# A change to a kernel

A Trainium2 kernel in raw Bass. Each change is traced through the code before it is run; then its result is given, and at the end why.

## The inputs

From the reference program:

~~~python
kernel_name = 'mk_perceiver_d1_seqx_r4_b5f8c8'
~~~

The reference program's inputs, by name, type and shape:

~~~text
x: float32 [64, 32, 256]
ctx_768: float32 [64, 257, 192]
L0_xattn_Wq: float32 [256, 256]
L0_xattn_bq: float32 [256]
L0_xattn_Wk: float32 [192, 256]
L0_xattn_bk: float32 [256]
L0_xattn_Wv: float32 [192, 256]
L0_xattn_bv: float32 [256]
L0_xattn_Wo: float32 [256, 256]
L0_xattn_bo: float32 [256]
L0_attn_W: float32 [256, 256]
L0_attn_proj: float32 [256]
L0_attn_concat_w: float32 [256, 512]
L0_attn_concat_b: float32 [256]
L0_ffn_Wg: float32 [8, 256]
L0_ffn_W1: float32 [8, 1024, 256]
L0_ffn_b1: float32 [8, 1024]
L0_ffn_Wo: float32 [256, 512]
L0_ffn_bo: float32 [256]
~~~

## The kernel

This version passes the check below. Parts that the changes do not touch are left out, as marked.

~~~python
from contextlib import ExitStack
import numpy as np
import concourse.bass as bass
from concourse import mybir
ALU = mybir.AluOpType
ACT = mybir.ActivationFunctionType
AX = mybir.AxisListType
F32 = mybir.dt.float32
F32R = mybir.dt.float32r
F16 = mybir.dt.float16
I32 = mybir.dt.int32
T, NQ, C, CK, NK = 64, 32, 256, 192, 257
NKP = 258
VH = 17
NT = T * NQ
NTILE = NT // 128
# ... lines 17 to 19 left out
E, HF = 8, 512
# ... lines 21 to 24 left out
C_ID = 0
# ... lines 26 to 31 left out
C_ONE = 498
# ... lines 33 to 35 left out
C_END = 659
# ... lines 37 to 59 left out
def head_order():
    j, half, hh, gl, dd = np.meshgrid(*(np.arange(n) for n in (2, 2, 2, 2, 16)), indexing="ij")
    return (half * 128 + (2 * j + gl) * 32 + hh * 16 + dd).reshape(-1)
def build(nc, d, out, vx_d, w1_d, y_d, g_d):
    ctx = ExitStack()
    with ctx:
        def sem(name):
            return ctx.enter_context(nc.semaphore(name))
# ... lines 68 to 73 left out
        def put(name, shape, dt=F32):
            size = 2 if dt == F16 else 4
            for n in shape[1:]:
                size *= n
            size = -(-size // 32) * 32
            at, end = top[0]
            assert at + size <= end, (name, at + size - end)
            top[0][0] += size
            return nc.alloc_sbuf_tensor_at(name, shape, dt, offset=at)
        area(0, 27)
        cst = put("cst", [128, C_END])
        xb = put("xb", [128, NTILE, C])
# ... lines 86 to 88 left out
        mv = put("mv", [128, NTILE, 2])
        rs = put("rs", [128, NTILE])
        epw = put("epw", [128, 2, NTILE])
        spare = put("spare", [128, 2, E])
        gl = put("gl", [128, NTILE, E])
        g8 = put("g8", [128, NTILE, E])
# ... lines 95 to 98 left out
        gs = put("gs", [128, 4, NTILE])
# ... lines 100 to 109 left out
        WgT = put("WgT", [128, 2, 32])
        ident = cst[:, C_ID:C_ID + 128]
# ... lines 112 to 220 left out
        with nc.Block() as block:
            @block.sync
            def _(sp):
# ... lines 224 to 228 left out
                sp.dma_start(cst[:, 0:C_MN], d["cst"][:, 0:C_MN]).then_inc(s_id, 16)
# ... lines 230 to 249 left out
                sp.dma_start(cst[:, C_MN:C_END], d["cst"][:, C_MN:C_END]).then_inc(s_c2, 16)
# ... lines 251 to 284 left out
                for j in range(3, NPAIR):
# ... lines 286 to 301 left out
                    if j == 3:
# ... lines 303 to 306 left out
                        sp.dma_start(WgT[:, :, :], d["WgT"].rearrange("(k p) n -> p k n", p=128)).then_inc(s_w2, 16)
# ... lines 308 to 318 left out
            def _(g):
# ... lines 320 to 324 left out
                def rstd(c):
# ... lines 326 to 329 left out
                    g.tensor_tensor(rs[:, k], mv[:, k, 1], epw[:, 0, k], ALU.add).then_inc(s_ep, 1)
                    g.wait_ge(s_ep, 3 + c)
                    g.tensor_tensor(rs[:, k], rs[:, k], epw[:, 1, k], ALU.pow).then_inc(s_rs, 1)
                    g.wait_ge(s_rs, c + 1)
                def wlow(n, h):
# ... lines 335 to 337 left out
                    g.tensor_tensor(lo[:, c], wA[:, n % 2, c], hi[:, c].bitcast(F32), ALU.subtract).then_inc(s_wsd, 1)
                    g.wait_ge(s_wsd, 2 * n + h + 1)
                rstd(0)
                def split(j, n):
# ... lines 342 to 354 left out
                    else:
                        g.wait_ge(s_lo, 2 * j + 1)
                        g.tensor_tensor(hA[64:128, b, 1, :, :], cx[64:128, b, 1, :, :],
                                        hA[64:128, b, 1, :, :].bitcast(F32), ALU.subtract).then_inc(s_lo, 1)
# ... lines 359 to 392 left out
                for i in range(T + 2):
# ... lines 394 to 408 left out
                    if i % 3 == 0 and 0 <= q < 2 * E:
                        g.wait_ge(w_h, q + 1)
                        g.tensor_tensor(whl[q % 2][:, 1, :], wst[q % 2][:, :], whl[q % 2][:, 0, :].bitcast(F32),
                                        ALU.subtract).then_inc(w_l, 1)
# ... lines 413 to 420 left out
                    if 49 <= i < 49 + NTILE:
                        m = i - 49
                        g.tensor_tensor(xb[:, m, :], xb[:, m, :], base[:, :], ALU.add).then_inc(s_xbb, 1)
                        g.wait_ge(s_xbb, m + 1)
            @block.vector
            def _(v):
                def stats(first, count):
                    for n in range(first, first + count):
                        v.bn_stats(st[:, n, :], xa[:, n, :]).then_inc(s_st, 1)
                    for n in range(first, first + count):
                        v.wait_ge(s_st, n + 1)
                        v.bn_aggr(mv[:, n, :], st[:, n, :]).then_inc(s_mv, 1)
# ... lines 433 to 436 left out
                def qevac(c):
                    for m in range(2):
                        v.wait_ge(s_q, 2 * c + m + 1)
                        v.tensor_scalar(qT[:, m, 512 * c:512 * c + 512], held("q", c, m)[:, :], bcol[:, m:m + 1], 0.25,
                                        ALU.add, ALU.mult).then_inc(s_qe, 1)
# ... lines 442 to 449 left out
                v.tensor_tensor(wL[:, :, :], wA[:, :, :], wH[:, :, :].bitcast(F32), ALU.subtract).then_inc(s_wl, 1)
# ... lines 451 to 457 left out
                def base_row():
                    v.wait_ge(s_c2, 16)
                    v.wait_ge(s_base, 1)
                    v.tensor_tensor(base[:, :], held("b")[:, 0:C], bcc[:, 0, :], ALU.add).then_inc(s_basee, 1)
# ... lines 462 to 478 left out
                def total(i):
# ... lines 480 to 483 left out
                    v.tensor_tensor(Os[:, i % 2, :, :].rearrange("p a b -> p (a b)"), pO[:, 0:4 * VH],
                                    tm[:, i % 2, :, :].rearrange("p a b -> p (a b)"), ALU.add).then_inc(s_oa, 1)
# ... lines 486 to 520 left out
            def _(a):
                def qchunk(c):
                    for k in range(2):
# ... lines 524 to 526 left out
                        a.activation(xnT[:, k, :], held("t", c, k)[:, :], ACT.Copy).then_inc(s_t0e, 1)
                def highs(j):
                    a.wait_ge(s_cx[j], 48)
                    for n in range(2):
                        a.activation(hA[:, j, n, :, :], cx[:, j, n, :, :], ACT.Copy).then_inc(s_hi, 1)
                a.wait_ge(s_fill, 1)
                a.activation(PT[:, 0, 1, 0, :], PT[:, 0, 0, 0, :], ACT.Copy).then_inc(s_fill, 1)
# ... lines 534 to 544 left out
                a.activation(wH[:, :, :], wA[:, :, :], ACT.Copy).then_inc(s_wh, 1)
# ... lines 546 to 571 left out
                for i in range(-1, T + 1):
# ... lines 573 to 588 left out
                    if i % 3 == 2 and 0 <= q < 2 * E:
# ... lines 590 to 592 left out
                        a.activation(whl[q % 2][:, 0, :], wst[q % 2][:, :], ACT.Copy).then_inc(w_h, 1)
                    if i in (9, 11, 29):
                        n = (9, 11, 29).index(i)
                        a.wait_ge([s_w2, s_w2, s_ws][n], [48, 48, 16][n])
                        a.activation(whalves(n)[0], wA[:, n % 2, :], ACT.Copy).then_inc(s_wsh, 1)
            @block.tensor
            def _(t):
# ... lines 600 to 605 left out
                def take(*key):
                    n = spot[key]
                    if n >= 3:
                        _, s, val = uses[n - 3]
                        t.wait_ge(s, val)
                    return B[4 + n % 3]
# ... lines 612 to 632 left out
                def kproj(i, m):
                    b = take("k", i, m)
# ... lines 635 to 638 left out
                def vproj(i):
                    b = take("v", i)
# ... lines 641 to 645 left out
                def scores(i):
# ... lines 647 to 650 left out
                    for g in range(4):
                        r = slice(32 * g, 32 * g + 32)
                        for m in range(2):
                            mm = t.matmul(B[g][64 * m:64 * m + 64, 0:NKP], QF[r, i % 2, m, :], kT[r, i % 2, m, :],
                                          start=True, stop=True, skip_group_check=True)
                        if g % 2:
                            mm.then_inc(s_s, 1)
                def transp(i, p):
                    b = take("p", i, p)
                    t.wait_ge(s_ex, 4 * i + 2 * p + 2)
                    for gg in range(2):
                        for c in range(2):
                            o = 256 * gg + 128 * c
                            mm = t.transpose(b[:, o:o + 128], Pm[:, i % 2, 2 * p + gg, 128 * c:128 * c + 128], ident)
                    mm.then_inc(s_t, 1)
                def weigh(i):
# ... lines 667 to 670 left out
                    for p in range(2):
                        t.wait_ge(s_pte[p], i + 1)
                        for gg in range(2):
                            g = 2 * p + gg
                            for c in range(2):
                                for h in range(4):
                                    r = slice(32 * h, 32 * h + 32)
                                    mm = t.matmul(pO[r, VH * g:VH * g + VH], PT[:, i % 2, p, 2 * gg + c, r],
                                                  Vs[:, i % 4, c, 4 * (h // 2) + g, h % 2, :], start=first,
                                                  stop=(c == 1), skip_group_check=True)
                                first = False
                    mm.then_inc(s_o, 1)
                def busy(n):
                    for _ in range(n):
                        t.matmul(B[0][:, :], cst[:, C_ONE:C_ONE + 128], cst[:, 0:512], start=True, stop=True,
                                 skip_group_check=True)
# ... lines 687 to 691 left out
                b = take("x")
# ... lines 693 to 697 left out
                def base_row():
                    t.wait_ge(s_c2, 16)
                    t.wait_ge(s_w3, 16 * 2)
                    b = take("b")
                    for k in range(2):
                        mm = t.matmul(b[:, 0:C], bcol[:, 4 + k:5 + k].broadcast_to([128, 128]), Wo[:, k, :],
# ... lines 704 to 738 left out
        yn = put("yn", [128, 4, C])
        gh = put("gh", [128, 2, 512])
        area(167, 187)
        hp = put("hp", [128, 2, 512])
        xn = put("xn", [128, 4, C])
# ... lines 744 to 749 left out
        nb = put("nb", [128, 2, NTILE])
# ... lines 751 to 760 left out
        ms = put("ms", [128, E])
        th = put("th", [128, E, 16])
        tb16 = put("tb16", [128, E, 16])
        tb0 = put("tb0", [128, 1])
        sel = put("sel", [128, 40])
# ... lines 766 to 772 stand in the diff
        bb = put("bb", [128, E, 1024])
        u_y = sem("u_y")
        u_x = sem("u_x")
        u_st = sem("u_st")
        u_mv = sem("u_mv")
        u_r = sem("u_r")
        u_rs = sem("u_rs")
        u_xn = sem("u_xn")
# ... lines 781 to 798 left out
        u_b2 = sem("u_b2")
        u_x3 = sem("u_x3")
# ... lines 801 to 808 left out
        f_st = sem("f_st")
        f_mv = sem("f_mv")
        f_r = sem("f_r")
        f_rs = sem("f_rs")
        f_yn = sem("f_yn")
# ... lines 814 to 827 stand in the diff
        w_b = sem("w_b")
        w_o = sem("w_o")
        m01 = cst[:, C_M01:C_M01 + 1]
        m10 = cst[:, C_M01 + 1:C_M01 + 2]
        uses = [(("y", c, h), u_x, 2 * c + h + 1) for c in range(2) for h in range(2)]
        for k in range(6):
# ... lines 834 to 850 left out
            if 0 <= k - 2 < 4:
                uses += [(("t3", k - 2, h), f_hi, 2 * (k - 2) + h + 1) for h in range(2)]
            if 0 <= c < 4:
                uses += [(("at", c), u_ate, c + 1)]
            if 0 <= k - 2 < 4:
                uses += [(("g", k - 2), f_gl, k - 1)]
# ... lines 857 to 866 stand in the diff
            if c == 0:
                t.wait_ge(u_i16, 3)
            t.wait_ge(u_mk, c + 1)
            t.wait_ge(u_cs, c + 1)
            t.matmul(b[:, 0:40].rearrange("p (n e) -> p n e", e=E), O16[:, :],
                     csum[:, c, 0:E].unsqueeze(1).broadcast_to([128, 5, E]), start=True, stop=False,
                     skip_group_check=True)
            for n in range(1, 5):
                t.matmul(b[:, E * n:40].rearrange("p (n e) -> p n e", e=E), O16[:, :], Mk[:, k:k + 5 - n, 0:E],
                         start=False, stop=False, skip_group_check=True)
            t.matmul(b[:, 0:32].rearrange("p (n e) -> p n e", e=E), U16[:, :], Mk[:, k:k + 4, 0:E],
                     start=False, stop=True, skip_group_check=True).then_inc(u_r2, 1)
        def slots(t, c):
            for k in range(2):
                t.wait_ge(u_ab, 2 * c + k + 1)
                for j in range(4 * k, 4 * k + 4):
                    mm = t.matmul(pI[:, 0:128], Bv[:, j, :], A16[:, j, :], start=(c == 0 and j == 0),
                                  stop=(c == 3 and j == 7), skip_group_check=True)
            mm.then_inc(u_iv, 1)
        def positions(v, link, c, b):
            k = slice(4 * c, 4 * c + 4)
            v.wait_ge(u_r2, c + 1)
            v.tensor_tensor(pr[:, :, :, :], oh[:, :, k, :],
                            b[:, 0:32].rearrange("p (n e) -> p n e", e=E).unsqueeze(1).broadcast_to([128, 2, 4, E]),
                            ALU.mult).then_inc(u_rk, 1)
            v.wait_ge(u_rk, c + 1)
            link(v.tensor_reduce(pf[:, :, k], pr[:, :, :, :], AX.X, ALU.add))
            link(v.tensor_copy(p8[:, :, :], pf[:, :, k]))
            link(v.tensor_scalar(rq[:, 0, :, :], p8[:, :, :], 127, None, ALU.bitwise_and))
            link(v.tensor_scalar(rq[:, 1, :, :], p8[:, :, :], 7, None, ALU.logical_shift_right))
            link(v.tensor_copy(rf[:, :, :, :], rq[:, :, :, :]))
            link(v.tensor_tensor(T16[:, :, :], i16[:, 0:16].unsqueeze(1).broadcast_to([128, 8, 16]),
                                 rf[:, 1, :, :].rearrange("p k j -> p (k j)").unsqueeze(2).broadcast_to([128, 8, 16]),
                                 ALU.is_equal))
        def marks(v, c):
            if c:
                v.wait_ge(u_iv, c)
            for k in range(2):
                v.tensor_tensor(Bv[:, 4 * k:4 * k + 4, :].rearrange("p j (e t) -> p j e t", t=16),
                                oht[:, k, :, :].unsqueeze(3).broadcast_to([128, 4, E, 16]),
                                T16[:, 4 * k:4 * k + 4, :].unsqueeze(2).broadcast_to([128, 4, E, 16]), ALU.mult)
                v.tensor_tensor(A16[:, 4 * k:4 * k + 4, :], i16[:, :].unsqueeze(1).broadcast_to([128, 4, 128]),
                                rf[:, 0, k, :].unsqueeze(2).broadcast_to([128, 4, 128]), ALU.is_equal).then_inc(u_ab, 1)
        with nc.Block() as block:
            @block.sync
            def _(sp):
                sp.wait_ge(s_ote, T)
                def load_expert(e):
# ... lines 915 to 922 stand in the diff
                    sp.wait_ge(w_s[p], 512)
                def load_bias(e):
                    sp.dma_start(bb[:, e, :], bcast(d["b1"][e], 128)).then_inc(w_b, 16)
                sp.dma_start(c2[:, :], d["c2"]).then_inc(u_c2, 16)
                for e in range(5):
# ... lines 928 to 930 left out
                sp.wait_ge(u_y, 8)
                load_expert(5)
                for c in range(3):
                    store_y(c)
                sp.wait_ge(u_o, 8)
# ... lines 936 to 942 stand in the diff
            def _(t):
                t.wait_ge(s_ote, T)
                t.wait_ge(s_w2, 48)
                t.wait_ge(s_wsd, 6)
                def take(*key):
                    n = place[key]
                    if n >= 7:
                        _, s, val = uses[n - 7]
                        t.wait_ge(s, val)
                    return B[n % 7]
                def attended(c):
                    for h in range(2):
                        b = take("y", c, h)
                        for jj in range(2):
                            j = 4 * c + 2 * h + jj
                            for m in range(2):
                                mm = t.matmul(b[:, C * jj:C * jj + C], OT[:, m, 128 * j:128 * j + 128], Wo[:, m, :],
                                              start=(m == 0), stop=(m == 1))
                        mm.then_inc(u_y, 1)
                def hidden(c):
                    t.wait_ge(u_tl, 2 * c + 2)
                    for m in range(2):
                        b = take("h", c, m)
                        e = 0
                        for h in range(2):
                            s = slice(128 * m, 128 * m + 128)
# ... lines 969 to 972 left out
                def turned(c):
                    for h in range(2):
                        b = take("t", c, h)
                        for j in range(4):
                            if c == 0 and j < 2:
                                t.wait_ge(u_xv, j + 1)
                            else:
                                t.wait_ge(u_xn, 4 * c + j - 1)
                            mm = t.transpose(b[:, 128 * j:128 * j + 128], xn[:, j, 128 * h:128 * h + 128], ident)
                        mm.then_inc(u_t, 1)
                def logits(c):
                    b = take("s", c)
                    for h in range(2):
                        t.wait_ge(u_he, 2 * c + h + 1)
                        for r in range(2):
                            mm = t.matmul(b[64 * r:64 * r + 64, 0:256].rearrange("p (j s) -> p j s", s=64),
                                          bcol[:, 6 + h:7 + h].broadcast_to([128, 64]),
                                          hp[:, h, :].rearrange("p (j r s) -> p j r s", r=2, s=64)[:, :, r, :],
                                          start=(h == 0), stop=(h == 1), skip_group_check=True)
                    mm.then_inc(u_sc, 1)
                def products(c):
                    for h in range(2):
                        b = take("Y", c, h)
                        e = 0
                        for jj in range(2):
                            s = slice(256 * h + 128 * jj, 256 * h + 128 * jj + 128)
                            for i in range(2):
                                for x, w in ((xTh, 0), (xTh, 1), (xTl, 0)):
                                    mm = t.matmul(b[:, C * jj:C * jj + C], x[:, c % 2, i, s], WcR[:, w, i, C:2 * C],
                                                  start=(e == 0), stop=(e == 11), skip_group_check=True)
                                    e += 1
                        mm.then_inc(u_yp, 1)
                def direct(c):
                    for h in range(2):
                        b = take("ay", c, h)
                        e = 0
                        for jj in range(2):
                            s = slice(256 * h + 128 * jj, 256 * h + 128 * jj + 128)
                            for i in range(2):
                                for x, w in ((xTh, 0), (xTh, 1), (xTl, 0)):
                                    t.matmul(b[:, C * jj:C * jj + C], x[:, c % 2, i, s], WcR[:, w, i, 0:C],
                                             start=(e == 0), stop=False, skip_group_check=True)
                                    e += 1
                def crossed(c):
                    b = take("at", c)
                    t.wait_ge(u_a, 2 * c + 2)
                    for j in range(4):
                        mm = t.transpose(b[:, 128 * j:128 * j + 128], Ab[:, j, :], ident)
                    mm.then_inc(u_at, 1)
                def mixed(c):
                    t.wait_ge(u_ate, c + 1)
                    t.wait_ge(u_yb, 2 * c + 2)
                    for h in range(2):
                        b = bank("ay", c, h)
                        for jj in range(2):
                            j = 2 * h + jj
                            mm = t.matmul(b[:, C * jj:C * jj + C], AT[:, j, :], Yv[:, j, :],
# ... lines 1030 to 1060 stand in the diff
                                 skip_group_check=True)
                attended(0)
                attended(1)
                for k in range(6):
                    c = k - 1
# ... lines 1066 to 1077 left out
                    if 0 <= k - 3 < 2:
                        rank(t, k - 3, take("r", k - 3))
                    if 0 <= c < 4:
                        direct(c)
                    if k == 5:
                        take("idle")
                        t.wait_ge(u_z, 8)
                        busy(2)
                        t.wait_ge(f_mv, 16)
                        busy(1)
                        rank(t, 2, take("r", 2))
                    if 0 <= k - 2 < 4:
                        lifted(k - 2)
                    if 0 <= c < 4:
                        crossed(c)
                    if 0 <= k - 2 < 4:
# ... lines 1094 to 1101 stand in the diff
                cnt = [0]
                def link(ins):
                    cnt[0] += 1
                    ins.then_inc(u_ch, 1)
                    v.wait_ge(u_ch, cnt[0])
                def bc(ap):
                    return ap.unsqueeze(2).broadcast_to([128, 4, E])
                def first(c):
                    for h in range(2):
                        v.wait_ge(u_y, 2 * c + h + 1)
                        j = 4 * c + 2 * h
                        v.tensor_tensor(xb[:, j:j + 2, :], bank("y", c, h)[:, :].rearrange("p (a c) -> p a c", a=2),
                                        xb[:, j:j + 2, :], ALU.add).then_inc(u_x, 1)
                    for j in range(4):
                        v.wait_ge(u_x, 2 * c + j // 2 + 1)
                        v.bn_stats(st[:, 4 * c + j, :], xb[:, 4 * c + j, :]).then_inc(u_st, 1)
                    for j in range(4 * c, 4 * c + 4):
                        v.wait_ge(u_st, j + 1)
                        v.bn_aggr(mv[:, j, :], st[:, j, :]).then_inc(u_mv, 1)
                def lowered(c):
                    if c >= 2:
                        v.wait_ge(u_o, 2 * (c - 1))
                    for h in range(2):
                        v.wait_ge(u_te, 2 * c + h + 1)
                        v.tensor_tensor(xTl[:, c % 2, h, :], bank("t", c, h)[:, :], xTh[:, c % 2, h, :].bitcast(F32),
                                        ALU.subtract).then_inc(u_tl, 1)
                def normed():
                    v.wait_ge(u_r, 2)
# ... lines 1130 to 1154 stand in the diff
                        if c:
                            v.wait_ge(u_o, 2 * c)
                        v.tensor_tensor(Yv[:, 2 * h:2 * h + 2, :], bank("Y", c, h)[:, :].rearrange("p (a c) -> p a c", a=2),
                                        bcc[:, 1, :].unsqueeze(1).broadcast_to([128, 2, C]), ALU.add).then_inc(u_yb, 1)
                def masked(c):
# ... lines 1160 to 1162 left out
                    v.tensor_tensor(L[:, :, :], bank("s", c)[:, 0:256].rearrange("p (j s) -> p j s", s=64),
                                    cst[:, C_MN:C_MN + 64].unsqueeze(1).broadcast_to([128, 4, 64]), ALU.add
# ... lines 1165 to 1167 left out
                def weighted(c):
                    v.wait_ge(u_ex, 4 * c + 4)
                    link(v.reciprocal(sm[:, 2, :], sm[:, 1, :]))
                    v.wait_ge(u_az, 1)
                    if c:
                        v.wait_ge(u_at, c)
                    for h in range(2):
                        r = slice(64 * h, 64 * h + 64)
# ... lines 1176 to 1182 stand in the diff
                        v.scalar_tensor_tensor(out=xb[:, j:j + 2, :],
                                               in0=zs[:, h, :].rearrange("p (a c) -> p a c", a=2), scalar=m01,
                                               in1=xb[:, j:j + 2, :], op0=ALU.mult, op1=ALU.add).then_inc(u_x3, 1)
                    for j in range(4 * c, 4 * c + 4):
                        v.wait_ge(u_x3, j // 2 + 1)
                        v.bn_stats(st[:, j, :], xb[:, j, :]).then_inc(f_st, 1)
                    for j in range(4 * c, 4 * c + 4):
                        v.wait_ge(f_st, j + 1)
# ... lines 1191 to 1199 stand in the diff
                    for j in range(4 * c, 4 * c + 4):
                        v.wait_ge(f_gt, 8 * c + j - 4 * c + 1)
                        v.max_index(gi[:, j, :], g8[:, j, :], gl[:, j, :]).then_inc(f_gt, 1)
                def chosen(c):
                    k = slice(4 * c, 4 * c + 4)
                    v.wait_ge(f_gt, 8 * c + 8)
                    link(v.tensor_copy(gs[:, 0:2, k], gi[:, k, 0:2].rearrange("p n a -> p a n")))
                    iot = cst[:, C_IOTA:C_IOTA + 8].unsqueeze(1).broadcast_to([128, 4, E])
                    v.tensor_tensor(oh[:, 0, k, :], iot, bc(gs[:, 0, k]), ALU.is_equal)
                    link(v.tensor_tensor(oh[:, 1, k, :], iot, bc(gs[:, 1, k]), ALU.is_equal))
                    v.tensor_tensor(Mk[:, k, 0:E], oh[:, 0, k, :], oh[:, 1, k, :], ALU.add).then_inc(u_mk, 1)
                    v.wait_ge(u_mk, c + 1)
                    v.tensor_tensor(oht[:, :, :, :], oh[:, :, k, :],
                                    cst[:, C_TOK + 4 * c:C_TOK + 4 * c + 4].unsqueeze(1).unsqueeze(3)
                                    .broadcast_to([128, 2, 4, E]), ALU.mult)
                    if c < 3:
                        link(v.tensor_reduce(ms[:, :], Mk[:, k, 0:E].rearrange("p n e -> p e n"), AX.X, ALU.add))
                        v.tensor_tensor(csum[:, c + 1, 0:E], csum[:, c, 0:E], ms[:, :], ALU.add).then_inc(u_cs, 1)
                v.wait_ge(s_ote, T)
                v.wait_ge(s_w2, 48)
                v.wait_ge(s_xbb, NTILE)
                v.memset(csum[:, 0, :], 0.0).then_inc(u_cs, 1)
                v.tensor_copy(i16[:, :], cst[:, C_I128:C_I128 + 128]).then_inc(u_i16, 1)
                v.tensor_copy(U16[:, :], cst[:, C_U:C_U + 128]).then_inc(u_i16, 1)
                v.tensor_copy(O16[:, :], cst[:, C_ONE:C_ONE + 128]).then_inc(u_i16, 1)
# ... lines 1225 to 1227 left out
                first(1)
                for k in range(6):
                    if 0 <= k - 2 < 4:
                        third(k - 2)
                    if k < 4:
# ... lines 1233 to 1245 stand in the diff
                    if 0 <= k - 3:
# ... lines 1247 to 1254 stand in the diff
                        best(k - 2)
                        chosen(k - 2)
            @block.gpsimd
            def _(g):
                g.wait_ge(s_ote, T)
                g.memset(Ab[:, :, :], 0.0).then_inc(u_az, 1)
                def scales(n, c, moments, step, done):
                    k = slice(4 * c, 4 * c + 4)
                    g.wait_ge(moments, 4 * c + 4)
                    g.tensor_tensor(rs[:, k], mv[:, k, 1], epw[:, 0, k], ALU.add).then_inc(step, 1)
                    g.wait_ge(step, 3 * c + 1)
                    g.tensor_tensor(rs[:, k], rs[:, k], epw[:, 1, k], ALU.pow).then_inc(step, 1)
# ... lines 1267 to 1279 stand in the diff
                def normed(c):
# ... lines 1281 to 1287 stand in the diff
                                     scale=rs[:, n:n + 1]).then_inc(u_xn, 1)
# ... lines 1289 to 1300 stand in the diff
                        if c:
                            a.wait_ge(u_sc, c)
                        a.activation(hp[:, m, :], bank("h", c, m)[:, :], ACT.Tanh).then_inc(u_he, 1)
                def highs(c):
                    if c >= 2:
                        a.wait_ge(u_o, 2 * (c - 1))
                    for h in range(2):
                        a.wait_ge(u_t, 2 * c + h + 1)
                        a.activation(xTh[:, c % 2, h, :], bank("t", c, h)[:, :], ACT.Copy).then_inc(u_te, 1)
                def exps(c):
# ... lines 1311 to 1313 left out
                    for j in range(4):
                        a.activation(L[:, j, :], L[:, j, :], ACT.Exp, bias=sm[:, 0, j:j + 1],
                                     accum_out=sm[:, 1, j:j + 1]).then_inc(u_ex, 1)
                def weights(c):
                    a.wait_ge(u_at, c + 1)
                    if c:
# ... lines 1320 to 1330 stand in the diff
                        if c:
# ... lines 1332 to 1338 stand in the diff
                        a.activation(gh[:, h, :], bank("t3", c, h)[:, :], ACT.Copy).then_inc(f_hi, 1)
                normed(0)
                for k in range(6):
                    if 0 <= k - 1 < 4:
                        squashed(k - 1)
                    if k < 4:
# ... lines 1345 to 1352 stand in the diff
                        gate_in(k - 2)
# ... lines 1354 to 1362 stand in the diff
        xl = put("xl", [128, 2, 2, 128], F32R)
        WoT = put("WoT", [128, 4, C])
        area(199, 207.75)
        sg = put("sg", [128, 2, 512])
        gg = put("gg", [128, 2, 512])
# ... lines 1368 to 1373 left out
        pi = put("pi", [128, 2, NTILE], I32)
# ... lines 1375 to 1382 left out
        fo = put("fo", [128, NTILE, C])
# ... lines 1384 to 1410 left out
        with nc.Block() as block:
            @block.sync
            def _(sp):
# ... lines 1414 to 1418 left out
                for j in range(NTILE):
# ... lines 1420 to 1424 left out
            def _(g):
                g.wait_ge(r_iv, 1)
                g.wait_ge(f_yd, 64)
# ... lines 1428 to 1437 left out
                for j in range(NTILE):
# ... lines 1439 to 1446 left out
            def glu(v, i):
# ... lines 1448 to 1454 left out
                v.tensor_tensor(sg[:, i % 2, :], ab(i)[1][:, :], bf[:, bass.DynSlice(w + 512, 512)], ALU.add
# ... lines 1456 to 1459 left out
                v.tensor_tensor(gg[:, i % 2, :], ab(i)[0][:, :], bf[:, bass.DynSlice(w, 512)], ALU.add
# ... lines 1461 to 1463 left out
                v.tensor_tensor(gg[:, i % 2, :], gg[:, i % 2, :], sg[:, i % 2, :], ALU.mult).then_inc(e_g, 1)
            def final(v, j):
                v.wait_ge(c_o, j + 1)
                v.tensor_tensor(fo[:, j, :], B[4 + j % 4][:, 0:C], xb[:, j, :], ALU.add).then_inc(c_f, 1)
            @block.vector
            def _(v):
                cnt = [0]
                def link(ins):
# ... lines 1472 to 1480 stand in the diff
                link(v.tensor_tensor(th[:, :, :], B[0][:, 32:40].unsqueeze(2).broadcast_to([128, E, 16]),
                                     cst[:, C_TH:C_TH + 16].unsqueeze(1).broadcast_to([128, E, 16]), ALU.is_gt))
                link(v.tensor_tensor(tb16[:, :, :], th[:, :, :], c2[:, 0:E].unsqueeze(2).broadcast_to([128, E, 16]),
                                     ALU.mult))
                link(v.tensor_reduce(tb0[:, :], tb16[:, :, :].rearrange("p e m -> p (e m)"), AX.X, ALU.add))
# ... lines 1486 to 1488 left out
                link(v.tensor_reduce(tj[:, 0, :], th[:, :, :], AX.X, ALU.add))
                v.wait_ge(r_i, 1)
                v.tensor_copy(inv[:, :], B[1][:, 0:40]).then_inc(r_iv, 1)
                link(v.tensor_tensor(lt[:, :, :], c2[:, 48:112].rearrange("p (a b) -> p a b", b=E),
                                     tj[:, 0, :].unsqueeze(1).broadcast_to([128, E, E]), ALU.mult))
                link(v.tensor_reduce(tj[:, 1, :], lt[:, :, :], AX.X, ALU.add))
                link(v.tensor_tensor(te[:, :, :], cst[:, C_I128:C_I128 + 40].unsqueeze(2).broadcast_to([128, 40, E]),
                                     tj[:, 1, :].unsqueeze(1).broadcast_to([128, 40, E]), ALU.is_ge))
                link(v.tensor_reduce(tf[:, :], te[:, :, :], AX.X, ALU.add))
                link(v.tensor_scalar(tf[:, :], tf[:, :], float(E - 1), None, ALU.min))
                v.tensor_scalar(ew[:, 0, :], tf[0:1, :], 4096.0, None, ALU.mult).then_inc(r_sel, 1)
                v.tensor_scalar(ew[:, 1, :], tf[0:1, :], 1024.0, None, ALU.mult).then_inc(r_sel, 1)
                link(v.tensor_tensor(tj[:, 2, :], tj[:, 1, :], tj[:, 0, :], ALU.subtract))
                link(v.tensor_scalar(tj[:, 2, :], tj[:, 2, :], 128.0, None, ALU.mult))
                v.wait_ge(f_ge, 2)
                link(v.tensor_reduce(gs[:, 2, :], gl[:, :, :], AX.X, ALU.add))
                link(v.reciprocal(gs[:, 0, :], gs[:, 2, :]))
                link(v.tensor_tensor(gs[:, 1, :], gs[:, 1, :], gs[:, 0, :], ALU.mult))
                link(v.tensor_tensor(gs[:, 2, :], gs[:, 0, :], gs[:, 1, :], ALU.add))
                link(v.tensor_scalar(gs[:, 2, :], gs[:, 2, :], 1e-9, None, ALU.add))
                link(v.reciprocal(gs[:, 3, :], gs[:, 2, :]))
                link(v.tensor_tensor(cmb[:, :, :], gs[:, 0:2, :],
                                     gs[:, 3, :].unsqueeze(1).broadcast_to([128, 2, NTILE]), ALU.mult))
                link(v.tensor_tensor(gs[:, 0, :], cmb[:, 0, :], cmb[:, 1, :], ALU.add))
                def rows():
                    link(v.tensor_tensor(oh[:, :, :, :].rearrange("p k n e -> p (k n) e"),
                                         oh[:, :, :, :].rearrange("p k n e -> p (k n) e"),
                                         tj[:, 2, :].unsqueeze(1).broadcast_to([128, 2 * NTILE, E]), ALU.mult))
                    link(v.tensor_reduce(gs[:, 2:4, :].rearrange("p k n -> p (k n)"),
                                         oh[:, :, :, :].rearrange("p k n e -> p (k n) e"), AX.X, ALU.add))
                    link(v.tensor_tensor(pf[:, :, :], pf[:, :, :], gs[:, 2:4, :], ALU.add))
                    v.tensor_copy(pi[:, :, :], pf[:, :, :]).then_inc(r_pi, 1)
                v.wait_ge(r_sel, 4)
                for i in range(NS):
                    v.wait_ge(e_hi, i + 1)
                    v.tensor_tensor(xl[:, i % 2, :, :].rearrange("p k n -> p (k n)"), tb(i)[:, 0:C],
                                    xh[:, i % 2, :, :].rearrange("p k n -> p (k n)").bitcast(F32), ALU.subtract
# ... lines 1526 to 1530 left out
                    if i >= 2 and i - 2 < NTILE:
                        n = i - 2
                        v.scalar_tensor_tensor(out=xb[:, n, :], in0=bcc[:, 2, :], scalar=gs[:, 0, n:n + 1],
                                               in1=xb[:, n, :], op0=ALU.mult, op1=ALU.add).then_inc(r_b3, 1)
                glu(v, NS - 1)
                v.wait_ge(r_b3, NTILE)
                for j in range(NTILE):
# ... lines 1538 to 1540 left out
                    v.tensor_scalar(zc[:, j % 2, :], cg[:, j % 4, 0, :], cmb[:, 0, j:j + 1], None, ALU.mult
# ... lines 1542 to 1544 left out
                    v.scalar_tensor_tensor(out=zc[:, j % 2, :], in0=cg[:, j % 4, 1, :], scalar=cmb[:, 1, j:j + 1],
                                           in1=zc[:, j % 2, :], op0=ALU.mult, op1=ALU.add).then_inc(c_z, 1)
                    if j >= 2:
                        final(v, j - 2)
                final(v, NTILE - 2)
                final(v, NTILE - 1)
            @block.scalar
            def _(a):
                def high(i):
# ... lines 1554 to 1556 left out
                    a.activation(xh[:, i % 2, :, :].rearrange("p k n -> p (k n)"), tb(i)[:, 0:C], ACT.Copy
                                 ).then_inc(e_hi, 1)
                a.wait_ge(f_gs, 2)
                a.activation(gs[:, 1, :], gs[:, 1, :], ACT.Exp).then_inc(f_ge, 1)
                a.activation(gl[:, :, :], gl[:, :, :], ACT.Exp).then_inc(f_ge, 1)
# ... lines 1562 to 1567 left out
                for j in range(NTILE):
# ... lines 1569 to 1571 left out
                    a.activation(zT[:, j % 2, :], B[j % 2][:, :], ACT.Copy).then_inc(c_te, 1)
            @block.tensor
            def _(t):
                rank(t, 3, B[0])
                def busy(n, width=512):
                    for _ in range(n):
                        t.matmul(B[6][:, 0:width], cst[:, C_ONE:C_ONE + 128], cst[:, 0:width], start=True, stop=True,
                                 skip_group_check=True)
# ... lines 1580 to 1588 left out
                def turn(i):
# ... lines 1590 to 1592 left out
                    for k in range(2):
                        mm = t.transpose(tb(i)[:, 128 * k:128 * k + 128], Xg[:, i % 3, 128 * k:128 * k + 128], ident)
# ... lines 1595 to 1621 left out
                for _ in range(12):
                    t.matmul(B[2][:, :], cst[:, C_ONE:C_ONE + 128], cst[:, 0:512], start=True, stop=True,
                             skip_group_check=True)
# ... lines 1625 to 1684 left out
~~~

## The check

Each version is built for the chip and then run in the instruction-level simulator with its race detector on. The run must end, and the outputs must be finite and agree with the reference within bounds. A version can fail by a data race, a semaphore race, a deadlock, NaN or inf, wrong values, a read of memory that it has not written, or a refusal by the build. The simulator fills memory that was never written with NaN and refuses most reads of bytes that still belong to an earlier tile. The race detector takes semaphore waits and drains, with what follows from them, as order. Queue order serves between TensorE's matmuls and transposes, except in the row-tile case below; on another engine it does not order a compute instruction's write after an earlier compute instruction's read, whatever the distance. It also counts as data races, when nothing orders them, two engines on one PSUM bank and 32-partition quadrant, reads included; two matmuls from different row tiles of one tiling mode into one bank and quadrant; and two Pool instructions in which different Q7 cores both read or both write the same 16 partitions, the cores being counted from each operand's start partition. A wait on an engine's compute instruction covers its earlier compute instructions. Most reads of SBUF or PSUM bytes last written under another tensor's name are refused, padding included.

## Change 1, to the kernel above

~~~diff
--- before.py
+++ after.py
@@ -766,7 +766,10 @@
         iT = put("iT", [128, 128])
         U16 = put("U16", [128, 128], F16)
         O16 = put("O16", [128, 128], F16)
-        gc = put("gc", [128, 128])
+        s8 = put("s8", [128, E])
+        um = put("um", [128, 4, E])
+        ka = put("ka", [128, NTILE])
+        kb = put("kb", [128, NTILE])
         area(26.8125, 27)
         pf = put("pf", [128, 2, NTILE])
         area(167, 199)
@@ -814,14 +817,13 @@
         f_yd = sem("f_yd")
         f_t = sem("f_t")
         f_hi = sem("f_hi")
-        f_g = sem("f_g")
         f_gm = sem("f_gm")
-        f_gc = sem("f_gc")
         f_gl = sem("f_gl")
         f_gs = sem("f_gs")
         f_ge = sem("f_ge")
-        f_yv = sem("f_yv")
-        f_hv = sem("f_hv")
+        f_s8 = sem("f_s8")
+        f_um = sem("f_um")
+        u_k = sem("u_k")
         u_xv = sem("u_xv")
         f_gt = sem("f_gt")
         w_r = sem("w_r")
@@ -857,10 +859,6 @@
         place = {u[0]: n for n, u in enumerate(uses)}
         def bank(*key):
             return B[place[key] % 7]
-        def by_vector(c):
-            return 3 if c == 3 else 2
-        def on_scalar(c):
-            return 4 * c + 2
         pI = B[7]
         def rank(t, c, b):
             k = 4 * c
@@ -915,8 +913,7 @@
                     sp.dma_start(W1[:, 4096 * e:4096 * e + 4096].bitcast(F32), w1_d[e].rearrange("p a k n -> p (a k n)")
                                  ).then_inc(w_r, 16)
                 def store_y(c):
-                    sp.wait_ge(f_yn, min(2 * c + 2, 7))
-                    sp.wait_ge(f_yv, 2 * c + by_vector(c))
+                    sp.wait_ge(f_yn, 4 * c + 4)
                     sp.dma_start(y_d.rearrange("(n p) c -> p n c", p=128)[:, 4 * c:4 * c + 4, :], yn[:, :, :]
                                  ).then_inc(f_yd, 16)
                 for p in range(2):
@@ -936,7 +933,6 @@
                 load_expert(6)
                 load_expert(7)
                 store_y(3)
-                sp.wait_ge(u_b2, 4)
                 for e in range(5):
                     load_bias(e)
             @block.tensor
@@ -1030,31 +1026,31 @@
                                           start=False, stop=(jj == 1), skip_group_check=True)
                         mm.then_inc(u_o, 1)
                 def lifted(c):
-                    for h in range(2):
-                        b = take("t3", c, h)
-                        for j in range(4):
-                            if j < by_vector(c):
-                                t.wait_ge(f_yv, 2 * c + j + 1)
-                            else:
-                                t.wait_ge(f_yn, 2 * c + j + 1 - by_vector(c))
-                            mm = t.transpose(b[:, 128 * j:128 * j + 128], yn[:, j, 128 * h:128 * h + 128], ident)
+                    for p in range(2):
+                        b = take("t3", c, p)
+                        t.wait_ge(u_x3, 2 * c + p + 1)
+                        for h in range(2):
+                            for jj in range(2):
+                                o = 256 * h + 128 * jj
+                                mm = t.transpose(b[:, o:o + 128], xb[:, 4 * c + 2 * p + jj, 128 * h:128 * h + 128],
+                                                 ident)
                         mm.then_inc(f_t, 1)
                 def gated(c):
                     b = take("g", c)
-                    for h in range(2):
-                        if c < 3:
-                            t.wait_ge(f_hi, 2 * c + h + 1)
-                        elif h == 0:
-                            t.wait_ge(f_hi, 7)
-                        else:
-                            t.wait_ge(f_hv, 1)
-                        for j in range(4):
-                            mm = t.matmul(b[32 * j:32 * j + 32, 0:128], WgT[:, h, :], gh[:, h, 128 * j:128 * j + 128],
+                    if c == 0:
+                        for h in range(2):
+                            mm = t.matmul(b[:, 64:64 + E], cst[:, C_ONE:C_ONE + 128], WgT[:, h, 0:E],
                                           start=(h == 0), stop=(h == 1), skip_group_check=True)
+                        mm.then_inc(f_s8, 1)
+                    for p in range(2):
+                        t.wait_ge(f_hi, 2 * c + p + 1)
+                        for jj in range(2):
+                            o = E * (2 * p + jj)
+                            for h in range(2):
+                                x = 256 * h + 128 * jj
+                                mm = t.matmul(b[:, o:o + E], gh[:, p, x:x + 128], WgT[:, h, 0:E],
+                                              start=(h == 0), stop=(h == 1), skip_group_check=True)
                     mm.then_inc(f_gm, 1)
-                def turned_back(c):
-                    t.wait_ge(f_gc, c + 1)
-                    t.transpose(bank("g", c)[:, 128:256], gc[:, :], ident).then_inc(f_g, 1)
                 def busy(n):
                     for _ in range(n):
                         t.matmul(bank("idle")[:, :], cst[:, C_ONE:C_ONE + 128], cst[:, 0:512], start=True, stop=True,
@@ -1094,8 +1090,6 @@
                         gated(k - 2)
                     if 0 <= c < 4:
                         mixed(c)
-                    if 0 <= k - 2 < 4:
-                        turned_back(k - 2)
                 slots(t, 2)
             @block.vector
             def _(v):
@@ -1130,25 +1124,6 @@
                     for j in range(2):
                         v.tensor_scalar(xn[:, j, :], xb[:, j, :], mv[:, j, 0:1], rs[:, j:j + 1],
                                         ALU.subtract, ALU.mult).then_inc(u_xv, 1)
-                def final_norm(c):
-                    if c:
-                        v.wait_ge(f_t, 2 * c)
-                        v.wait_ge(f_yd, 16 * c)
-                    v.wait_ge(f_r, 3 * c + 2)
-                    for j in range(by_vector(c)):
-                        n = 4 * c + j
-                        v.tensor_scalar(yn[:, j, :], xb[:, n, :], mv[:, n, 0:1], rs[:, n:n + 1],
-                                        ALU.subtract, ALU.mult).then_inc(f_yv, 1)
-                def gate_in():
-                    v.wait_ge(f_t, 8)
-                    v.wait_ge(f_gm, 3)
-                    v.tensor_copy(gh[:, 1, :], bank("t3", 3, 1)[:, :]).then_inc(f_hv, 1)
-                def kept(c):
-                    if c == 0:
-                        v.wait_ge(u_xv, 2)
-                    v.wait_ge(u_xn, on_scalar(c))
-                    v.scalar_tensor_tensor(out=xb[:, 4 * c:4 * c + 4, :], in0=xn[:, :, :], scalar=m10,
-                                           in1=xb[:, 4 * c:4 * c + 4, :], op0=ALU.mult, op1=ALU.add).then_inc(u_b2, 1)
                 def values(c):
                     for h in range(2):
                         v.wait_ge(u_yp, 2 * c + h + 1)
@@ -1176,7 +1151,7 @@
                         v.tensor_tensor(Ab[r, :, 64 * h:64 * h + 64], L[r, :, :],
                                         sm[r, 2, :].unsqueeze(2).broadcast_to([64, 4, 64]), ALU.mult).then_inc(u_a, 1)
                 def third(c):
-                    v.wait_ge(u_b2, c + 1)
+                    v.wait_ge(u_b2, 4 * c + 4)
                     for h in range(2):
                         v.wait_ge(u_z, 2 * c + h + 1)
                         j = 4 * c + 2 * h
@@ -1191,9 +1166,17 @@
                         v.bn_aggr(mv[:, j, :], st[:, j, :]).then_inc(f_mv, 1)
                 def best(c):
                     k = slice(4 * c, 4 * c + 4)
-                    v.wait_ge(f_g, c + 1)
-                    v.tensor_copy(gl[:, k, :], bank("g", c)[:, 128:256].rearrange("p (n e) -> p n e", e=32)[:, :, 0:E]
-                                  ).then_inc(f_gl, 1)
+                    if c == 0:
+                        v.wait_ge(f_s8, 1)
+                        v.tensor_copy(s8[:, :], bank("g", 0)[:, 64:64 + E]).then_inc(f_s8, 1)
+                        v.wait_ge(f_s8, 2)
+                    v.wait_ge(f_mv, 4 * c + 4)
+                    v.tensor_tensor(um[:, :, :], bc(mv[:, k, 0]), s8[:, :].unsqueeze(1).broadcast_to([128, 4, E]),
+                                    ALU.mult).then_inc(f_um, 1)
+                    v.wait_ge(f_um, c + 1)
+                    v.wait_ge(f_gm, c + 1)
+                    v.tensor_tensor(gl[:, k, :], bank("g", c)[:, 0:4 * E].rearrange("p (n e) -> p n e", e=E),
+                                    um[:, :, :], ALU.subtract).then_inc(f_gl, 1)
                     v.wait_ge(f_gl, c + 1)
                     for j in range(4 * c, 4 * c + 4):
                         v.max(g8[:, j, :], gl[:, j, :]).then_inc(f_gt, 1)
@@ -1233,13 +1216,9 @@
                         lowered(k)
                     if 0 <= k - 1 < 4:
                         masked(k - 1)
-                    if k < 4:
-                        kept(k)
                     if k == 5:
                         best(2)
                         chosen(2)
-                    if 0 <= k - 2 < 4:
-                        final_norm(k - 2)
                     if 0 <= k - 1 < 4:
                         weighted(k - 1)
                         values(k - 1)
@@ -1247,8 +1226,6 @@
                         positions(v, link, k - 3, bank("r", k - 3))
                     if k + 2 < 4:
                         first(k + 2)
-                    if k == 5:
-                        gate_in()
                     if 0 <= k - 3:
                         marks(v, k - 3)
                     if 0 <= k - 2 < 4 and k != 4:
@@ -1267,13 +1244,22 @@
                     g.tensor_scalar(nb[:, n, k], mv[:, k, 0], -1.0, 1.0, ALU.mult, ALU.mult).then_inc(step, 1)
                     g.wait_ge(step, 3 * c + 3)
                     g.tensor_tensor(nb[:, n, k], nb[:, n, k], rs[:, k], ALU.mult).then_inc(done, 1)
+                def keep(c):
+                    k = slice(4 * c, 4 * c + 4)
+                    g.wait_ge(u_rs, c + 1)
+                    g.tensor_scalar(ka[:, k], rs[:, k], m10, 1.0, ALU.mult, ALU.add).then_inc(u_k, 1)
+                    g.tensor_scalar(kb[:, k], nb[:, 0, k], m10, 1.0, ALU.mult, ALU.mult).then_inc(u_k, 1)
+                    g.wait_ge(u_k, 2 * c + 2)
                 scales(0, 0, u_mv, u_r, u_rs)
+                keep(0)
                 scales(0, 1, u_mv, u_r, u_rs)
+                keep(1)
                 for k in range(6):
                     if 0 <= k - 2 < 4:
                         scales(1, k - 2, f_mv, f_r, f_rs)
                     if k + 2 < 4:
                         scales(0, k + 2, u_mv, u_r, u_rs)
+                        keep(k + 2)
             @block.scalar
             def _(a):
                 a.wait_ge(s_ote, T)
@@ -1281,7 +1267,6 @@
                     a.wait_ge(u_rs, c + 1)
                     if c:
                         a.wait_ge(u_t, 2 * c)
-                        a.wait_ge(u_b2, c)
                     for j in range(2 * (c == 0), 4):
                         n = 4 * c + j
                         a.activation(xn[:, j, :], xb[:, n, :], ACT.Identity, bias=nb[:, 0, n:n + 1],
@@ -1289,12 +1274,19 @@
                 def final_norm(c):
                     a.wait_ge(f_rs, c + 1)
                     if c:
-                        a.wait_ge(f_t, 2 * c)
                         a.wait_ge(f_yd, 16 * c)
-                    for j in range(by_vector(c), 4):
+                    for j in range(4):
                         n = 4 * c + j
                         a.activation(yn[:, j, :], xb[:, n, :], ACT.Identity, bias=nb[:, 1, n:n + 1],
                                      scale=rs[:, n:n + 1]).then_inc(f_yn, 1)
+                def kept(c):
+                    a.wait_ge(u_k, 2 * c + 2)
+                    if c == 0:
+                        a.wait_ge(u_xv, 2)
+                    a.wait_ge(u_xn, 4 * c + 2)
+                    for n in range(4 * c, 4 * c + 4):
+                        a.activation(xb[:, n, :], xb[:, n, :], ACT.Identity, bias=kb[:, n:n + 1], scale=ka[:, n:n + 1]
+                                     ).then_inc(u_b2, 1)
                 def squashed(c):
                     for m in range(2):
                         a.wait_ge(u_h, 2 * c + m + 1)
@@ -1320,11 +1312,6 @@
                         a.wait_ge(u_o, 2 * c)
                     a.activation(AT[:, :, :].rearrange("p j n -> p (j n)"), bank("at", c)[:, :], ACT.Copy
                                  ).then_inc(u_ate, 1)
-                def gate_out(c):
-                    a.wait_ge(f_gm, c + 1)
-                    if c:
-                        a.wait_ge(f_g, c)
-                    a.activation(gc[:, :], bank("g", c)[:, 0:128], ACT.Copy).then_inc(f_gc, 1)
                 def outs(c):
                     for h in range(2):
                         a.wait_ge(u_o, 2 * c + h + 1)
@@ -1332,7 +1319,7 @@
                             a.wait_ge(u_x3, 2 * (c - 1) + h + 1)
                         a.activation(zs[:, h, :], bank("ay", c, h)[:, :], ACT.Tanh).then_inc(u_z, 1)
                 def gate_in(c):
-                    for h in range(2 - (c == 3)):
+                    for h in range(2):
                         a.wait_ge(f_t, 2 * c + h + 1)
                         if c:
                             a.wait_ge(f_gm, c)
@@ -1345,8 +1332,6 @@
                         highs(k)
                     if 0 <= k - 1 < 4:
                         exps(k - 1)
-                    if 0 <= k - 2 < 4:
-                        final_norm(k - 2)
                     if k + 1 < 4:
                         normed(k + 1)
                     if 0 <= k - 2 < 4:
@@ -1354,9 +1339,11 @@
                     if 0 <= k - 1 < 4:
                         weights(k - 1)
                     if 0 <= k - 2 < 4:
-                        gate_out(k - 2)
+                        final_norm(k - 2)
                     if 0 <= k - 1 < 4:
                         outs(k - 1)
+                    if k < 4:
+                        kept(k)
         area(155, 167)
         Xg = put("Xg", [128, 3, C])
         xh = put("xh", [128, 2, 2, 128], F32R)
@@ -1472,9 +1459,12 @@
                     cnt[0] += 1
                     ins.then_inc(r_c, 1)
                     v.wait_ge(r_c, cnt[0])
-                v.tensor_tensor(gs[:, 1, :], g8[:, :, 1], g8[:, :, 0], ALU.subtract).then_inc(f_gs, 1)
-                v.tensor_tensor(gl[:, :, :], gl[:, :, :], g8[:, :, 0].unsqueeze(2).broadcast_to([128, NTILE, E]),
-                                ALU.subtract).then_inc(f_gs, 1)
+                link(v.tensor_tensor(gs[:, 1, :], g8[:, :, 1], g8[:, :, 0], ALU.subtract))
+                v.tensor_tensor(gs[:, 1, :], gs[:, 1, :], rs[:, :], ALU.mult).then_inc(f_gs, 1)
+                link(v.tensor_tensor(gl[:, :, :], gl[:, :, :], g8[:, :, 0].unsqueeze(2).broadcast_to([128, NTILE, E]),
+                                     ALU.subtract))
+                v.tensor_tensor(gl[:, :, :], gl[:, :, :], rs[:, :].unsqueeze(2).broadcast_to([128, NTILE, E]),
+                                ALU.mult).then_inc(f_gs, 1)
                 positions(v, link, 3, B[0])
                 marks(v, 3)
                 v.wait_ge(u_c2, 16)
~~~

### Trace

1. The hunks in order.
- SBUF: `gc` leaves; `s8`, `um`, `ka`, `kb` arrive.
- Semaphores: `f_g`, `f_gc`, `f_yv`, `f_hv` go; `f_s8`, `f_um`, `u_k` come. `by_vector` and `on_scalar` go.
- SP: `store_y` waits on `f_yn` 4c+4; the wait on `u_b2` before the biases goes.
- TensorE: `lifted` transposes `xb` instead of `yn`; `gated` puts tokens on partitions and adds a column-sum group at columns 64:72; `turned_back` goes.
- VectorE: `final_norm`, `gate_in`, `kept` go; `third` waits on `u_b2` 4c+4; `best` copies `s8`, builds `um`, subtracts.
- Pool: `keep` makes `ka`, `kb`.
- ScalarE: `final_norm` takes all four tiles; `kept` rewrites `xb` in place; `gate_out` goes; the order within k changes.
- Last block: `rs` multiplies the logit differences.

2. Space. `gc` was 512 bytes. The new tiles take 32 + 128 + 64 + 64 = 288 bytes after rounding to 32, so the area shrinks.

3. Arithmetic of `kept`. The old result was xb + m10·xn, with xn = xb·rs + nb. The new one is xb·(1 + m10·rs) + m10·nb, with `ka` = rs·m10 + 1 and `kb` = nb·m10·1. These agree. `keep(0)` waits on `u_rs` 1, issues two increments and waits on `u_k` 2; `keep(3)` reaches 8. ScalarE `kept(c)` waits on 2c+2, the matching value.

4. Is `xb` still being read when `kept` writes it? For c=0 VectorE reads tiles 0 and 1 in `normed`, closed by `u_xv` 2. ScalarE reads 2 and 3, closed by `u_xn` 2. For c=1 the count is 6, for c=3 it is 14, which is all four of that chunk. The `bn_stats` readers precede `u_mv`, through which `u_rs` is reached. `third` waits on 4, 8, 12, 16, which closes the reverse direction.

5. Does removing the `u_b2` wait before `normed(c)` expose `xn`? The new `kept` no longer reads `xn`; the remaining reader is TensorE, and `u_t` 2c covers it.

6. `lifted(c)` waits on `u_x3` 2c+p+1, so p=0 has tiles 4c and 4c+1, and p=1 has the other two. The bank layout 256h + 128jj is copied to `gh[:, p]`, and `gated` reads x = 256h + 128jj. The indices agree: the product is x·Wg, [128 tokens, 8], at columns 8·(2p+jj), 0 to 31. Subtracting mean·s8 gives the logit without the positive factor `rs`, so the ranking stands, and the last block restores `rs` before the exponentials.

7. `gh` reuse: `gate_in(c)` waits on `f_gm` c, and `gated(c-1)` increments it after its last matmul. `um` reuse: the subtraction that reads it is followed by a wait on `f_gl` c+1. Both hold.

8. Bank g(0). In `gated(0)` the column-sum group writes `b[:, 64:64 + E]`, then `mm.then_inc(f_s8, 1)`. TensorE continues at once with `t.wait_ge(f_hi, 2 * c + p + 1)`, value 1, and writes `b[:, o:o + E]` at o=0 and 8, then after `f_hi` 2 at o=16 and 24, in the same 2 KiB bank on all 128 partitions. Only then does it raise `f_gm`.
On VectorE `best(0)` does `v.wait_ge(f_s8, 1)` and `v.tensor_copy(s8[:, :], bank("g", 0)[:, 64:64 + E])`. Is that read kept away from the later matmuls?

9. Direction one, matmuls before the copy. The `f_gm` wait in `best` stands after the copy and after `um`. `f_s8` reaches 1 before any token matmul. Earlier VectorE work in k=2 waits on `u_b2`, `u_z`, `u_sc`, `u_ex`, `u_yp`, `u_y`. In TensorE order `gated(0)` follows `crossed(1)`; only `mixed(1)` and `slots(t, 2)` are printed after it in that trip, and the first `mixed(1)` result, `u_o` 3, is not waited on by the printed VectorE code before `best(0)`. So no wait implies `f_gm` 1.

10. Direction two, the copy before the matmuls. TensorE would need `f_s8` 2 or something later from VectorE. It waits only on `f_hi`, raised by ScalarE `gate_in(0)`, whose waits are `f_t` 1 and 2. `f_t` comes from transposes that wait on `u_x3`, raised by `third(0)` well before `best(0)`. Nothing leads back to the `s8` copy. The two accesses are unordered.

11. Do disjoint columns excuse this? No. The Trainium skill's page on PSUM states that a TensorE write and a VectorE read of one bank and 32-partition quadrant collide whatever the columns, and asks for guarding by bank and quadrant. The check counts the pair as a data race.

12. Accumulation bits: each group in bank g completes before the next `start=True`, which clears bits and leaves data, so the `s8` columns keep their values. The values would be right where the collision is ignored.

13. The `rs` read in the last block. VectorE used to wait on `f_r` 3c+2 in `final_norm`; that wait is gone. The new multiplies read `rs[:, 12:16]`, written by Pool in `scales(1, 3)`. `best(3)` reaches VectorE through `f_gm` 4 and `f_hi` 8, and ScalarE issues `gate_in(3)` ahead of its `f_rs` 4 wait. No printed semaphore orders this read after the `pow`; only synchronisation at the block's end could, and the printed code does not settle that. It is a second possible race of the same kind.

14. Deadlock: `kept(k)` stands last in ScalarE's trip and needs Pool's `u_k`, which depends on `u_mv` from `first`; `third(k-2)` needs a `kept` two trips older. No cycle appears.

15. Ranking. The unordered copy of `s8` against the token matmuls in bank g(0) arises in k=2 and holds on the dependency graph of every schedule; the `rs` read comes later and is less certain. The forecast is a data race reported on the PSUM bank.

Verdict before the run: it fails with a data race (chance of passing: 6 in 100).

### Result

The version failed with a data race.

~~~text
PsumBankConflict: PSUM bank conflict (core 0): DVE READ(bank4) and the earlier PE WRITE(bank4) both use PSUM bank 4, partitions 0-31, and nothing orders them: the earlier instruction is PE instruction #4629 and engine DVE is only synchronized with PE instructions through #4621.
Prior Instruction I-10319 :  PE Matmult out=[dt.float32@bank4_set+24:[[512, 128], [1, 8]]] in=[dt.float32@WgT_71_set+32:[[64, 128], [1, 8]], dt.float32@gh_9971_set+896:[[1024, 128], [1, 128]]] start_tensor_calc=False stop_tensor_calc=True tile_size=(128, 128) tile_position=(0, 0)  update:S[f_gm]++1
Current Instruction I-10809 : DVE TensorCopy wait:S[f_s8]>=1 out=[dt.float32@s8_9998_set:[[8, 128], [1, 8]]] in=[dt.float32@bank4_set+64:[[512, 128], [1, 8]]]  update:S[f_s8]++1
~~~

## Trying a fix

Steps 8 to 11 found it: DVE's TensorCopy at bank4+64, holding only `f_s8` 1, meets PE #4629, the bank4+24 matmul raising `f_gm`; order reaches #4621. The copy needs `f_gm` 1. Step 13's `rs` read gets `f_rs` 4.

~~~diff
--- before.py
+++ after.py
@@ -1169,4 +1169,5 @@
                     if c == 0:
                         v.wait_ge(f_s8, 1)
+                        v.wait_ge(f_gm, 1)
                         v.tensor_copy(s8[:, :], bank("g", 0)[:, 64:64 + E]).then_inc(f_s8, 1)
                         v.wait_ge(f_s8, 2)
@@ -1461,4 +1462,5 @@
                     v.wait_ge(r_c, cnt[0])
                 link(v.tensor_tensor(gs[:, 1, :], g8[:, :, 1], g8[:, :, 0], ALU.subtract))
+                v.wait_ge(f_rs, 4)
                 v.tensor_tensor(gs[:, 1, :], gs[:, 1, :], rs[:, :], ALU.mult).then_inc(f_gs, 1)
                 link(v.tensor_tensor(gl[:, :, :], gl[:, :, :], g8[:, :, 0].unsqueeze(2).broadcast_to([128, NTILE, E]),
~~~

With `f_gm` 1 ahead of the copy, all of `gated(0)` precedes it; the column sums stay in place because later groups clear bits, not data. `best(0)` already waited for that count, so no new cycle is expected. `f_rs` gains one increment per `scales(1, c)`, four in all, after the `pow`. No space changes. The main risk is another fault hidden behind the first report, in lines not printed. Chance of passing: 82 in 100.

The patched version passed the check.

The run confirms the pair of `f_gm` 1 and `f_rs` 4, untried on a chip; the message names only the bank. `f_gm` 1 cures that fault; the `f_rs` wait is not shown to be needed. Given up: copy and `um` product overlapping the token matmuls; the `f_s8` 1 wait is redundant. By the same rule, holding those matmuls for `f_s8` 2, or giving the column sums another bank whose other accesses are ordered against the copy, would also remove the fault; neither was run.

## Why change 1 failed

The rule is in the stated check and on the Trainium skill's PSUM page: two engines may not be in one bank and 32-partition quadrant at once, disjoint columns included. Before the change `best` waited on `f_g`, raised by the transpose that was the last write to the bank.

By that page a chip would be harmed where the accesses overlap: `PSUM_COLLISION`, and mostly wrong data for the reader. That is not run here.

The trace in hindsight. The forecast was right and its cause is the reported one. Steps 8 to 11 decided it.

Step 9 is false in two items. It puts `slots(t, 2)` "in that trip", but the line stands after the loop over k, so of the two only `mixed(1)` follows `gated(0)` in k=2. The other is "Earlier VectorE work in k=2 waits on" a list ending in `u_y`. `first(k + 2)` needs k + 2 < 4, so at k=2 it does not run; its last trip is k=1. The list also omits `u_te`, `u_az`, `u_at` and `u_o` 2, and its `u_sc` rests on left-out lines of `masked`. The conclusion stands, since the message shows that synchronization stops short of the token matmul.

Step 13's doubt about `rs` drew no report. The patched version settles it by waiting for `f_rs` 4 before the first multiply by `rs`; whether another order already protected that read is not printed, and the run does not tell.

To carry over. When a second matmul group is put into a PSUM bank that another engine reads, check that every TensorE write to that bank and quadrant is ordered either before the read or after it, not merely the group whose columns are read.
